# A change to a kernel

A Trainium2 kernel in raw Bass. Each change is traced through the code before it is run; then its result is given, and at the end why.

## The inputs

The reference program's inputs, by name, type and shape:

~~~text
L0_attn_hidden_states: float32 [8, 512, 128]
L0_attn_W_in: float32 [128, 256]
L0_attn_W_xproj: float32 [128, 40]
L0_attn_W_dt: float32 [8, 128]
L0_attn_b_dt: float32 [128]
L0_attn_A_log: float32 [128, 16]
L0_attn_D: float32 [128]
L0_attn_W_out: float32 [256, 128]
L0_attn_K_x: float32 [128, 1, 4]
L0_attn_b_x: float32 [128]
L0_attn_K_z: float32 [128, 1, 4]
L0_attn_b_z: float32 [128]
L0_ffn_router_w: float32 [16, 128]
L0_ffn_bias: float32 [16]
L0_ffn_gate_w: float32 [16, 128, 128]
L0_ffn_up_w: float32 [16, 128, 128]
L0_ffn_down_w: float32 [16, 128, 128]
L0_ffn_sh_gate_w: float32 [128, 256]
L0_ffn_sh_up_w: float32 [128, 256]
L0_ffn_sh_down_w: float32 [256, 128]
~~~

## The kernel

This version passes the check below. Parts that the changes do not touch are left out, as marked.

~~~python
import numpy as np
import concourse.bass as bass
from concourse import mybir
from collections import namedtuple
from contextlib import ExitStack
FP32 = mybir.dt.float32
F32R = mybir.dt.float32r
ALU = mybir.AluOpType
ACT = mybir.ActivationFunctionType
AX = mybir.AxisListType
P = 128
D = 128
BATCH, SEQ = 8, 512
TT = SEQ // P
E, NSH = 16, 2
NE = E + NSH
BLOCKS = BATCH * NE
GROUPS, TOP_EXPERTS, TOP_GROUPS = 4, 4, 2
EPG = E // GROUPS
ROUTE_SCALE = 2.5
NS, RANK, TAPS = 16, 8, 4
EPS = 1e-5
LAG = 4
ACTS = 3
C_SLOTS = 8
PARTS = 2
PAIRS = NS // 2
ALL_PAIRS = BATCH * PAIRS
RING = 4
SUM_LAG = 3
LOG1P = ((1.009357526868805, 1.1060679102671753), (-0.08225465651132796, 3.2574848537500833),
         (-1.4247416849819245, 2.7021171047885773), (-2.3216944609803276, 0.4324090385033215))
LOG1P_SCALE = 0.00523258431847857
def need(eng, sem, n):
    if n > 0:
        eng.wait_ge(sem, n)
class Steps:
    def __init__(self, eng, sem, base):
        self.eng, self.sem, self.base, self.n = eng, sem, base, 0
    def do(self, ins):
        ins.then_inc(self.sem, 1)
        self.n += 1
    def settle(self):
        need(self.eng, self.sem, self.base + self.n)
def program(nc, x_in, w_in, w_xproj, w_dt, b_dt, a_log, d_skip, w_out, k_x, b_x, k_z, b_z,
            router_w, route_bias, gate_w, up_w, down_w, sh_gate_w, sh_up_w, sh_down_w, out):
    ctx = ExitStack()
    with ctx:
        def sb(name, shape, dt=FP32):
            return ctx.enter_context(nc.sbuf_tensor(name, shape, dt))
        x_sb = sb("x_sb", [P, BATCH, TT, D])
        ident = sb("ident", [P, P])
        w_hi = sb("w_hi", [P, NE, 3, P], F32R)
        w_lo = sb("w_lo", [P, NE, 3, P], F32R)
        stage = sb("stage", [P, NE, 3, P])
        xn = sb("xn", [P, 2, TT, D])
        stats = sb("stats", [P, 2, TT, 6])
        mean_var = sb("mean_var", [P, 2, TT, 2])
        var_eps = sb("var_eps", [P, 2, TT])
        minus_half = sb("minus_half", [P, 2, TT])
        rstd = sb("rstd", [P, 2, TT])
        shift = sb("shift", [P, 2, TT])
        bank = [ctx.enter_context(nc.psum_tensor(f"bank{n}", [P, 2, SEQ], FP32)) for n in range(4)]
        router_sb = sb("router_sb", [P, E])
        bias_sb = sb("bias_sb", [P, E])
        sel_n_row = sb("sel_n_row", [P, NS])
        before = sb("before", [P, GROUPS, GROUPS])
        same_tile = sb("same_tile", [P, 2 * TT, E])
        xt = sb("xt", [P, 2, SEQ])
        x_parts = sb("x_parts", [P, 2, 2, SEQ], F32R)
        x_hi, x_lo = x_parts[:, :, 0], x_parts[:, :, 1]
        sg = sb("sg", [P, 2, SEQ])
        act = sb("act", [P, ACTS, SEQ])
        with nc.sbuf_tensor("states", [P, 2, 2, SEQ], FP32) as states:
            pass
        act_hi = sb("act_hi", [P, LAG, SEQ], F32R)
        with nc.sbuf_tensor("z_third", [P, SEQ], FP32) as z_third:
# ... lines 78 to 82 left out
        c_dram = nc.dram_tensor("c_dram", (2, BATCH, E, SEQ), FP32, kind="Internal").ap()
        c2_dram = nc.dram_tensor("c2_dram", (BATCH, NS, SEQ), FP32, kind="Internal").ap()
# ... lines 85 to 128 left out
        norm = Norm(nc, ctx, shared)
# ... lines 130 to 132 left out
        f1.after, f2.mamba = mamba, mamba
        with nc.Block() as block:
            @block.sync
            def _(sp):
                setup.load(sp)
                f1.load_weights_of_rows(sp)
                mamba.load_c(sp)
                f2.load_weights_of_rows(sp)
# ... lines 141 to 180 left out
            def _(dve):
# ... lines 182 to 184 left out
                for g, _ in enumerate(f1.dve_blocks(dve)):
                    if g in (4, 8):
                        setup.dve_low_part(dve, 2 + g // 4)
                    if g in HEAD_DVE:
                        next(head)
                front = f2.dve_front_pieces(dve)
# ... lines 191 to 201 left out
                f2.dve_last(dve, f2.misc)
            @block.tensor
            def _(pe):
                f1.pe_front(pe)
# ... lines 206 to 210 left out
                        next(head)
                mamba.pe_between(pe)
                front = f2.pe_front_pieces(pe)
                for g, _ in enumerate(mamba.pe_pairs(pe)):
                    if g in FRONT_PE:
                        next(front)
                tail = mamba.pe_tail(pe)
                next(tail)
                for g, _ in enumerate(f2.pe_blocks(pe)):
                    if g == 0:
                        next(tail)
                        next(tail)
                    if g == 1:
                        next(tail)
                f2.pe_last(pe)
HEAD_DVE = (101, 102, 104, 126, 127, 129, 134, 135, 136, 137)
HEAD_POOL = (102, 127, 129)
HEAD_ACT = (105, 106, 109, 113, 117, 120, 124, 125, 128, 131, 132, 133, 135, 137)
HEAD_PE = (108, 111, 112, 115, 116, 119, 122, 123, 127, 130, 133, 134)
FRONT_DVE = {41: 1, 43: 1, 45: 1, 54: 2, 55: 2, 56: 2, 57: 2, 58: 2, 59: 1, 60: 1, 61: 1}
FRONT_POOL = (44, 58)
FRONT_ACT = (46, 48, 50, 52, 54, 56, 62)
FRONT_PE = (49, 51, 52, 61)
class Setup:
    CHUNKS = [(0, NSH), (NSH, 6), (6, 10), (10, 14), (14, NE)]
    SELECTS = 1 + PARTS
    def __init__(self, nc, ctx, m):
        self.nc, self.m = nc, m
        def sem(name):
            return ctx.enter_context(nc.semaphore(name))
        self.x_loaded = [sem("x_first"), sem("x_second"), sem("x_rest")]
        self.router_loaded, self.bias_loaded, self.small_loaded = (
            sem("router_loaded"), sem("bias_loaded"), sem("small_loaded"))
        self.experts_loaded = [sem(f"experts_loaded{n}") for n in range(len(self.CHUNKS))]
        self.idents, self.selects, self.consts, self.halves = (
            sem("idents"), sem("selects"), sem("consts"), sem("halves"))
        self.selector_done, self.edges = sem("selector_done"), sem("edges")
        self.hi_done, self.lo_done = sem("hi_done"), [sem(f"lo_done{n}") for n in range(len(self.CHUNKS))]
        self.taps_done, self.xp_pe, self.xp_act = sem("taps_done"), sem("xp_pe"), sem("xp_act")
        self.a_step = sem("a_step")
    def load(self, sp):
        m = self.m
        x_sb, stage, x_in = m["x_sb"], m["stage"], m["x_in"]
        def load_x(a, b, done):
            sp.dma_start(x_sb[:, a:b], x_in[a:b].rearrange("b (t p) d -> p b t d", p=P)).then_inc(done, 16)
        load_x(0, 1, self.x_loaded[0])
        sp.dma_start(m["router_sb"][:, :], m["router_w"]).then_inc(self.router_loaded, 16)
        for n, ((a, b), done) in enumerate(zip(self.CHUNKS, self.experts_loaded)):
            if a == 0:
                srcs = (m["sh_gate_w"].rearrange("d (q f) -> d q f", q=NSH),
                        m["sh_up_w"].rearrange("d (q f) -> d q f", q=NSH),
# ... lines 262 to 275 left out
                 (m["w_bc"][:, 0], m["w_xproj"][:, RANK:]), (m["w_bc"][:, 1], m["w_xproj"][:, RANK:]),
                 (m["w_out_sb"][:, :, :], m["w_out"].rearrange("(h c) d -> c h d", h=2)),
                 (m["b_x_sb"][:, :], m["b_x"]), (m["b_z_sb"][:, :], m["b_z"]), (m["b_dt_sb"][:, :], m["b_dt"]),
                 (m["d_sb"][:, :], m["d_skip"]), (m["a_log_sb"][:, :], m["a_log"])]
        for dst, src in small:
            sp.dma_start(dst, src).then_inc(self.small_loaded, 16)
        self.small = 16 * len(small)
    def wait_small(self, eng):
        eng.wait_ge(self.small_loaded, self.small)
    def wait_row(self, eng, row):
        eng.wait_ge(self.x_loaded[min(row, 2)], 16)
    def pool_first(self, pool):
        nc, m = self.nc, self.m
        nc.gpsimd.memset(m["ident"][:], 0.0).then_inc(self.idents, 1)
        nc.gpsimd.memset(m["before"][:], 1.0).then_inc(self.idents, 1)
        nc.gpsimd.memset(m["minus_half"][:], -0.5).then_inc(self.halves, 1)
        pool.wait_ge(self.halves, 1)
        pool.wait_ge(self.idents, 2)
        nc.gpsimd.affine_select(out=m["ident"][:], in_=m["ident"][:], compare_op=ALU.not_equal, fill=1.0, base=0,
                                pattern=[[-1, P]], channel_multiplier=1).then_inc(self.idents, 1)
        nc.gpsimd.affine_select(out=m["before"][:], in_=m["before"][:], compare_op=ALU.is_gt, fill=0.0, base=0,
                                pattern=[[1, GROUPS], [-1, GROUPS]], channel_multiplier=0).then_inc(self.idents, 1)
        steps = Steps(pool, self.selects, 0)
        row = m["sel_n_row"]
        steps.do(nc.gpsimd.memset(row[:], 0.0))
        for part in range(PARTS):
            steps.settle()
            steps.do(nc.gpsimd.affine_select(out=row[:], in_=row[:], compare_op=ALU.not_equal, fill=1.0,
                                             base=-part * 2 * NS, pattern=[[-1, NS]], channel_multiplier=1))
        assert steps.n == self.SELECTS
        for v in (m["x_pad"][:, 0:1], m["x_pad"][:, SEQ + 1:SEQ + TAPS - 1], m["bc_parts"][:].bitcast(FP32)):
            nc.gpsimd.memset(v, 0.0).then_inc(self.edges, 1)
    def low_part(self, engine, queue, n):
        a, b = self.CHUNKS[n]
        flat = lambda v: v[:, a:b].rearrange("p e n c -> p (e n c)")
        queue.wait_ge(self.hi_done, n + 1)
        engine.tensor_tensor(flat(self.m["w_lo"]), flat(self.m["stage"]),
                             flat(self.m["w_hi"]).bitcast(FP32), ALU.subtract).then_inc(self.lo_done[n], 1)
    def pool_low_parts(self, pool):
        for n in (1, 2):
            self.low_part(self.nc.gpsimd, pool, n)
    def dve_low_part(self, dve, n):
        self.low_part(self.nc.vector, dve, n)
    def pe_wait_parts(self, pe, k):
        for n, (a, _) in enumerate(self.CHUNKS):
            if k == a:
                pe.wait_ge(self.lo_done[n], 1)
    def act_high_parts(self, ae, n):
        a, b = self.CHUNKS[n]
        ae.wait_ge(self.experts_loaded[n], 48)
        self.nc.scalar.activation(self.m["w_hi"][:, a:b], self.m["stage"][:, a:b], ACT.Copy
                                  ).then_inc(self.hi_done, 1)
    def act_selector(self, ae):
        m = self.m
        ae.wait_ge(self.selects, self.SELECTS)
        self.nc.scalar.activation(m["sel_n"][:], m["sel_n_row"][:], ACT.Copy).then_inc(self.selector_done, 1)
    def pool_taps(self, pool, n):
        m = self.m
        h, k = divmod(n, TAPS)
        self.wait_small(pool)
        self.nc.gpsimd.tensor_tensor(m["w_tap"][:, h, k, :], m["w_in_sb"][:, h, :], m["taps_row"][:, h, :, k],
                                     ALU.mult).then_inc(self.taps_done, 1)
    def dve_consts(self, dve):
        nc, m = self.nc, self.m
        zero = Steps(dve, self.consts, 0)
        zero.do(nc.vector.memset(m["same_tile"][:], 1.0))
        for n, (a, b) in enumerate(LOG1P):
            if n == len(LOG1P) - 1:
                b *= LOG1P_SCALE
            zero.do(nc.vector.memset(m["log_consts"][:, 2 * n:2 * n + 1], a))
            zero.do(nc.vector.memset(m["log_consts"][:, 2 * n + 1:2 * n + 2], b))
        zero.settle()
        zero.do(nc.vector.memset(m["same_tile"][:, :, 0:1], 0.0))
        zero.settle()
    def pe_delta_weight(self, pe, step, f1):
        nc, m = self.nc, self.m
        if step == 0:
            self.wait_small(pe)
            f1.onto_misc(pe, self.xp_act, 1)
            nc.tensor.transpose(f1.misc[0:RANK, 0:P], m["w_xp"][:, 0:RANK], m["ident"][:, :]).then_inc(self.xp_pe, 1)
        else:
            f1.onto_misc(pe, self.xp_act, 2)
            nc.tensor.matmul(f1.misc[:, 0:P], m["w_xp_t"][:, :], m["w_dt_sb"][:, :], start=True,
                             stop=True).then_inc(self.xp_pe, 1)
    def act_delta_weight(self, ae, step, misc):
        nc, m = self.nc, self.m
        ae.wait_ge(self.xp_pe, step + 1)
        dst, src = (m["w_xp_t"][:, :], misc[0:RANK, 0:P]) if step == 0 else (m["w_delta"][:, :], misc[:, 0:P])
        nc.scalar.activation(dst, src, ACT.Copy).then_inc(self.xp_act, 1)
    def act_decay_rates(self, ae):
        nc, m = self.nc, self.m
        self.wait_small(ae)
        nc.scalar.activation(m["a_neg"][:, :], m["a_log_sb"][:, :], ACT.Exp).then_inc(self.a_step, 1)
        ae.wait_ge(self.a_step, 1)
        nc.scalar.mul(m["a_neg"][:, :], m["a_neg"][:, :], -1.0).then_inc(self.a_step, 1)
class Norm:
    ROW_STEPS = 2 * TT
    def __init__(self, nc, ctx, m):
        self.nc, self.m = nc, m
        def sem(name):
            return ctx.enter_context(nc.semaphore(f"norm_{name}"))
        self.step, self.mv_ready, self.var_ready, self.rstd_ready = (
            sem("step"), sem("mv_ready"), sem("var_ready"), sem("rstd_ready"))
        self.shift_ready, self.xn_ready, self.xt_ready = sem("shift_ready"), sem("xn_ready"), sem("xt_ready")
    def dve_stats(self, dve, r):
        nc, m = self.nc, self.m
        q, steps = r % 2, Steps(dve, self.step, r * TT)
        for t in range(TT):
            steps.do(nc.vector.bn_stats(m["stats"][:, q, t, :], m["x_sb"][:, r % BATCH, t, :]))
    def dve_aggregate(self, dve, r):
        nc, m = self.nc, self.m
        dve.wait_ge(self.step, (r + 1) * TT)
        for t in range(TT):
            last = nc.vector.bn_aggr(m["mean_var"][:, r % 2, t, :], m["stats"][:, r % 2, t, :])
        last.then_inc(self.mv_ready, 1)
    def pool_root(self, pool, r, rows):
        nc, m = self.nc, self.m
        q = slice(r % 2, r % 2 + rows)
        pool.wait_ge(self.mv_ready, r + rows)
        need(pool, self.xn_ready, r - 2 + rows)
        nc.gpsimd.tensor_scalar(m["var_eps"][:, q, :], m["mean_var"][:, q, :, 1], EPS, None, ALU.add
                                ).then_inc(self.var_ready, rows)
        pool.wait_ge(self.var_ready, r + rows)
        nc.gpsimd.tensor_tensor(m["rstd"][:, q, :], m["var_eps"][:, q, :], m["minus_half"][:, q, :], ALU.pow
                                ).then_inc(self.rstd_ready, rows)
    def dve_shift(self, dve, r, rows):
        nc, m = self.nc, self.m
        q = slice(r % 2, r % 2 + rows)
        dve.wait_ge(self.rstd_ready, r + rows)
        nc.vector.scalar_tensor_tensor(m["shift"][:, q, :], m["mean_var"][:, q, :, 0], -1.0, m["rstd"][:, q, :],
                                       ALU.mult, ALU.mult).then_inc(self.shift_ready, rows)
    def act_apply(self, ae, r):
        nc, m = self.nc, self.m
        q = r % 2
        ae.wait_ge(self.shift_ready, r + 1)
        need(ae, self.xt_ready, r - 1)
        for t in range(TT):
            last = nc.scalar.activation(m["xn"][:, q, t, :], m["x_sb"][:, r % BATCH, t, :], ACT.Identity,
                                        scale=m["rstd"][:, q, t:t + 1], bias=m["shift"][:, q, t:t + 1])
        last.then_inc(self.xn_ready, 1)
    def pe_transpose(self, pe, r, dst):
        nc, m = self.nc, self.m
        pe.wait_ge(self.xn_ready, r + 1)
        for t in range(TT):
            last = nc.tensor.transpose(dst[:, t * P:(t + 1) * P], m["xn"][:, r % 2, t, :], m["ident"][:, :])
        last.then_inc(self.xt_ready, 1)
Prep = namedtuple("Prep", "apply turn copy logits scores route comb_turn comb_copy")
SLOW = Prep((6, 7), (8, 10), (9, 11), 13, 14, {15 + n: 1 for n in range(13)}, (30, 32), (31, 33))
QUICK = Prep((5, 6), (7, 9), (8, 10), 12, 13, {14 + n: 2 for n in range(7)}, (23, 25), (24, 26))
class Ffn:
    FIRST_STEPS, ROUTE_STEPS = 27, 25
    PAIRED = {2: 9, 4: 37, 6: 73}, {2: 1, 4: 37, 6: 73}
    def __init__(self, nc, ctx, m, p, setup, norm, c_dram, out):
        self.nc, self.m, self.p, self.setup, self.norm = nc, m, p, setup, norm
        self.c_dram, self.out, self.first = c_dram, out, p * 2 * BATCH
        bank = m["bank"]
        self.h_bank, self.u_bank, self.s_bank = bank[0], bank[1], bank[2]
        self.acc, self.misc = bank[3][:, 0, :], bank[3][:, 1, :]
        self.misc_reader = None
        self.mamba = self.after = None
        def sem(name):
            return ctx.enter_context(nc.semaphore(f"f{p + 1}_{name}"))
# ... lines 438 to 448 left out
        self.route_step = sem("route_step")
        self.stored = sem("stored") if out is not None else None
        self.spread_ready = sem("spread_ready") if out is None else None
        self.scratch = self.s_bank[:, 1, :] if out is None else self.acc
    def route_score(self, r, rows):
        nt = rows * TT
        if r == 0:
            return self.scratch[:, 0:nt * E].rearrange("p (t e) -> p t e", t=nt)
        return self.m["score"][:, TT * (r % 2):TT * (r % 2) + nt]
    def step_of(self, g):
        for r, at in reversed(self.PAIRED[self.p].items()):
            if at <= g < at + 2 * NE:
                return r, g - at
        return None, None
    def steps_of(self, r):
        return QUICK if self.p == 0 and r == 2 else SLOW
    def rows_before(self, r):
        if self.p:
            return r // 2
        return r if r < 2 else 1 + r // 2
    def load_weights_of_rows(self, sp):
        m = self.m
        rows = None if self.out is None else self.out.rearrange("b (t p) d -> b p t d", p=P)
        def store_row(r):
            sp.wait_ge(self.ct_copied, r + 1)
            sp.dma_start(self.c_dram[r], m["c_rows"][0:E, r % 2, :]).then_inc(self.ct_stored, 16)
        store_row(0)
        for r in range(BATCH):
            sp.wait_ge(self.ct_stored, 16 * (r + 1))
            for e in range(2 if self.p == 0 and r == 0 else 0, E):
# ... lines 479 to 485 left out
                if rows is not None and r and e == E - 4:
                    sp.wait_ge(self.x_added, r)
                    sp.dma_start(rows[r - 1], m["x_sb"][:, r - 1]).then_inc(self.stored, 16)
            if r == 0 or r % 2 and r + 1 < BATCH:
                store_row(r + 1)
        if rows is not None:
            sp.wait_ge(self.x_added, BATCH)
            sp.dma_start(rows[BATCH - 1], m["x_sb"][:, BATCH - 1]).then_inc(self.stored, 16)
            sp.wait_ge(self.stored, 16 * BATCH)
    def pool_low_x(self, pool, r):
        m, q = self.m, r % 2
        pool.wait_ge(self.x_hi_ready, r + 1)
        self.nc.gpsimd.tensor_tensor(m["x_lo"][:, q], m["xt"][:, q], m["x_hi"][:, q].bitcast(FP32),
                                     ALU.subtract).then_inc(self.x_lo_ready, 1)
    def pool_front(self, pool):
        self.norm.pool_root(pool, self.first, 1)
        self.norm.pool_root(pool, self.first + 1, 1)
        self.pool_low_x(pool, 0)
    def pool_front_pieces(self, pool):
        self.norm.pool_root(pool, self.first, 2)
        yield
        self.pool_low_x(pool, 0)
        yield
# ... lines 509 to 525 left out
    def act_copy_xt(self, ae, r):
        nc, m = self.nc, self.m
        ae.wait_ge(self.norm.xt_ready, self.first + r + 1)
        need(ae, self.x_lo_ready, r - 1)
        nc.scalar.activation(m["xt"][:, r % 2], self.misc, ACT.Copy).then_inc(self.xt_copied, 1)
    def act_high_x(self, ae, r):
        nc, m = self.nc, self.m
        ae.wait_ge(self.xt_copied, r + 1)
        nc.scalar.activation(m["x_hi"][:, r % 2], m["xt"][:, r % 2], ACT.Copy).then_inc(self.x_hi_ready, 1)
    def act_scores(self, ae, r, rows):
        nc, m = self.nc, self.m
        b, tiles = self.rows_before(r), slice(TT * (r % 2), TT * (r % 2 + rows))
        flat = lambda v: v[:, tiles].rearrange("p t e -> p (t e)")
        ae.wait_ge(self.logits_ready, b + 1)
        nc.scalar.activation(flat(m["th"]), self.misc[:, 0:rows * TT * E], ACT.Tanh, scale=0.5
                             ).then_inc(self.tanh_ready, 1)
        ae.wait_ge(self.tanh_ready, b + 1)
        nc.scalar.activation(self.route_score(r, rows).rearrange("p t e -> p (t e)"), flat(m["th"]), ACT.Copy, scale=0.5, bias=0.5
                             ).then_inc(self.score_ready, 1)
    def act_copy_ct(self, ae, r):
        nc, m = self.nc, self.m
        ae.wait_ge(self.ct_ready, r + 1)
        need(ae, self.ct_stored, 16 * (r - 1))
        nc.scalar.activation(m["c_rows"][0:E, r % 2], self.misc[0:E, :], ACT.Copy).then_inc(self.ct_copied, 1)
    def act_read_acc(self, ae, i):
        ae.wait_ge(self.down_done, (i + 1) * NE)
        need(ae, self.ot_ready, i)
        self.nc.scalar.activation(self.m["out_t"][:, :], self.acc, ACT.Copy, scale=0.5).then_inc(self.acc_read, 1)
    def act_front(self, ae):
        norm, setup = self.norm, self.setup
        self.nc.scalar.preload_act_table_set("silu_and_others")
        norm.act_apply(ae, self.first)
        self.act_copy_xt(ae, 0)
        self.act_high_x(ae, 0)
        setup.act_high_parts(ae, 0)
        self.act_scores(ae, 0, 1)
        norm.act_apply(ae, self.first + 1)
        setup.act_high_parts(ae, 1)
    def act_front_pieces(self, ae):
        norm = self.norm
# ... lines 566 to 582 left out
        nc, m, norm = self.nc, self.m, self.norm
# ... lines 584 to 633 left out
    def act_last(self, ae):
        self.act_read_acc(ae, BATCH - 1)
    def dve_route(self, dve, r, rows):
        nc, m = self.nc, self.m
        b, nt = self.rows_before(r), rows * TT
# ... lines 639 to 682 left out
        s.do(nc.vector.tensor_tensor(g_ge, g_ge, m["before"][:].unsqueeze(1).broadcast_to([P, nt, GROUPS, GROUPS]),
                                     ALU.mult))
# ... lines 685 to 739 left out
    def dve_front(self, dve):
        norm, setup = self.norm, self.setup
        for r in range(2):
            setup.wait_row(dve, r)
            norm.dve_stats(dve, r)
            norm.dve_aggregate(dve, r)
            norm.dve_shift(dve, r, 1)
        setup.dve_low_part(dve, 0)
        dve.wait_ge(setup.bias_loaded, 16)
        dve.wait_ge(setup.idents, 4)
        for _ in self.dve_route(dve, 0, 1):
            pass
    def dve_front_pieces(self, dve):
        norm = self.norm
        for r in range(2):
            norm.dve_stats(dve, self.first + r)
            norm.dve_aggregate(dve, self.first + r)
            yield
        norm.dve_shift(dve, self.first, 2)
        yield
        yield from self.dve_route(dve, 0, 2)
    def dve_add(self, dve, i, src):
        m = self.m
        dve.wait_ge(self.ot_ready, i + 1)
        self.nc.vector.tensor_tensor(m["x_sb"][:, i], m["x_sb"][:, i], src.rearrange("p (t d) -> p t d", t=TT),
                                     ALU.add).then_inc(self.x_added, 1)
    def dve_last(self, dve, src):
        self.dve_add(dve, BATCH - 1, src)
    def dve_blocks(self, dve):
        nc, m, norm = self.nc, self.m, self.norm
# ... lines 770 to 814 left out
    def onto_misc(self, pe, sem, n):
        if self.misc_reader:
            pe.wait_ge(*self.misc_reader)
        self.misc_reader = sem, n
    def pe_transpose_xn(self, pe, r):
        self.onto_misc(pe, self.xt_copied, r + 1)
        self.norm.pe_transpose(pe, self.first + r, self.misc)
    def pe_logits(self, pe, r, rows):
        nc, m = self.nc, self.m
        self.onto_misc(pe, self.tanh_ready, self.rows_before(r) + 1)
        pe.wait_ge(self.xt_copied, r + rows)
        for n in range(rows * TT):
            q, t = (r + n // TT) % 2, n % TT
            last = nc.tensor.matmul(self.misc[:, n * E:(n + 1) * E], m["xt"][:, q, t * P:(t + 1) * P],
                                    m["router_sb"][:, :], start=True, stop=True)
        last.then_inc(self.logits_ready, 1)
    def pe_transpose_comb(self, pe, r):
        nc, m = self.nc, self.m
        self.onto_misc(pe, self.ct_copied, r + 1)
        pe.wait_ge(self.comb_ready, self.rows_before(r) + 1)
        for t in range(TT):
            last = nc.tensor.transpose(self.misc[0:E, t * P:(t + 1) * P], m["comb"][:, TT * (r % 2) + t, :],
                                       m["ident"][:, :])
        last.then_inc(self.ct_ready, 1)
    def pe_spread_first(self, pe):
        self.onto_misc(pe, self.w_done, 1)
        pe.wait_ge(self.ct_copied, 1)
        for e, dst in enumerate((self.misc, self.acc)):
            self.nc.tensor.matmul(dst, self.m["ident"][0:E, e:e + 1].broadcast_to([E, P]),
                                  self.m["c_rows"][0:E, 0, :], start=True, stop=True).then_inc(self.spread_ready, 1)
    def pe_down(self, pe, j):
        nc, m = self.nc, self.m
        i, k = divmod(j, NE)
        pe.wait_ge(self.lo_ready, j + 1)
        if k == 0:
            need(pe, self.acc_read, i)
            if self.p == 0 and i == 0:
                pe.wait_ge(self.w_done, 2)
            if self.mamba and i == 0:
                pe.wait_ge(self.mamba.rows_copied, 2 * BATCH)
        hi, lo = m["w_hi"][:, k, 2, :], m["w_lo"][:, k, 2, :]
        first, last = k == 0, k == NE - 1
        nc.tensor.matmul(self.acc, hi, m["act_hi"][:, j % LAG], start=first, stop=False, skip_group_check=True)
        nc.tensor.matmul(self.acc, lo, m["act_hi"][:, j % LAG], start=False, stop=False, skip_group_check=True)
        nc.tensor.matmul(self.acc, hi, m["act_lo"][:, j % LAG], start=False, stop=last,
                         skip_group_check=True).then_inc(self.down_done, 1)
    def pe_transpose_out(self, pe, i, dst):
        nc, m = self.nc, self.m
        pe.wait_ge(self.acc_read, i + 1)
        for t in range(TT):
            last = nc.tensor.transpose(dst[:, t * P:(t + 1) * P], m["out_t"][:, t * P:(t + 1) * P], m["ident"][:, :])
        last.then_inc(self.ot_ready, 1)
    def pe_product(self, pe, dst, n, g):
        nc, m = self.nc, self.m
        i, k = divmod(g, NE)
        x_hi, x_lo = m["x_hi"][:, i % 2], m["x_lo"][:, i % 2]
        if k == 0:
            pe.wait_ge(self.x_hi_ready, i + 1)
        nc.tensor.matmul(dst, m["w_hi"][:, k, n, :], x_hi, start=True, stop=False)
        nc.tensor.matmul(dst, m["w_lo"][:, k, n, :], x_hi, start=False, stop=False)
        if k == 0:
            pe.wait_ge(self.x_lo_ready, i + 1)
        return nc.tensor.matmul(dst, m["w_hi"][:, k, n, :], x_lo, start=False, stop=True)
    def pe_front(self, pe):
        pe.wait_ge(self.setup.idents, 4)
        self.pe_transpose_xn(pe, 0)
        pe.wait_ge(self.setup.router_loaded, 16)
        self.pe_logits(pe, 0, 1)
    def pe_front_pieces(self, pe):
        mamba = self.mamba
        pe.wait_ge(mamba.soft_act, mamba.SQUARES + (BATCH - 2) * mamba.ACT_SOFT + 2)
        self.pe_transpose_xn(pe, 0)
        yield
        self.pe_transpose_xn(pe, 1)
        yield
        self.pe_logits(pe, 0, 2)
        yield
        self.pe_transpose_comb(pe, 0)
        yield
    def pe_blocks(self, pe):
        for i in range(BATCH):
            for k in range(NE):
# ... lines 897 to 899 left out
                if self.mamba and g == 0:
                    pe.wait_ge(self.mamba.scan_done, ALL_PAIRS - 1)
                need(pe, self.sg_ready, g - 1)
                self.pe_product(pe, self.h_bank[:, g % 2], 0, g).then_inc(self.h_ready, 1)
                if i and k < LAG:
                    self.pe_down(pe, g - LAG)
                if self.mamba and g == 0:
                    pe.wait_ge(self.mamba.scan_done, ALL_PAIRS)
                need(pe, self.act_ready, g - 1)
                self.pe_product(pe, self.u_bank[:, g % 2], 1, g).then_inc(self.u_ready, 1)
                if k >= LAG:
# ... lines 911 to 933 left out
    def pe_last(self, pe):
        for j in range(BLOCKS - LAG, BLOCKS):
            self.pe_down(pe, j)
        self.onto_misc(pe, self.x_added, BATCH)
        self.pe_transpose_out(pe, BATCH - 1, self.misc)
class Mamba:
    ACT_SOFT, POOL_SOFT = 11, 5
    SQUARES = 7
    SOFT_PIECES = (0, 0, 0, 2, 2, 2, 0, 0)
    def __init__(self, nc, ctx, m, setup, norm, c_dram, f1):
        self.nc, self.m, self.setup, self.norm, self.c_dram, self.f1 = nc, m, setup, norm, c_dram, f1
# ... lines 945 to 954 left out
        last = room[:, (RING + 2) * size:(RING + 2) * size + SEQ]
# ... lines 956 to 960 left out
        def sem(name):
            return ctx.enter_context(nc.semaphore(f"mb_{name}"))
# ... lines 963 to 972 left out
    def state(self, g):
        n = g % RING
        if n >= 2:
            return self.staged[:, n - 2]
        return self.m["states"][:, n]
    def load_c(self, sp):
        m = self.m
        for i in range(BATCH):
# ... lines 981 to 983 left out
            for n in range(PAIRS):
                g = i * PAIRS + n
                if g < RING:
                    sp.wait_ge(self.f1.w_done, BATCH * E - C_SLOTS + 2 * g + 2)
                need(sp, self.mul_done, g - RING + 1)
                slot = m["c_ring"][:, 2 * (n % RING):2 * (n % RING) + 2, :]
                sp.dma_start(slot.rearrange("p s l -> p (s l)"),
                             self.c_dram[i, 2 * n:2 * n + 2].rearrange("s l -> (s l)").partition_broadcast(P)
                             ).then_inc(self.c_loaded[n % RING], 16)
    def pool_low_rows(self, pool, r):
        pool.wait_ge(self.rows_copied, 2 * (r + 1))
        low = self.m["bc_parts"][0:2 * NS, r % 2, :]
        self.nc.gpsimd.tensor_tensor(low, self.bc_rows[0:2 * NS, :], low.bitcast(FP32),
                                     ALU.subtract).then_inc(self.parts_ready, 1)
    def pool_soft(self, pool, r):
        nc, m, q = self.nc, self.m, r % 2
        _, relu, e, factors = self.soft_bufs
        count = Steps(pool, self.soft_mul, r * self.POOL_SOFT)
        for n, factor in enumerate(factors):
            pool.wait_ge(self.soft_act, self.SQUARES + r * self.ACT_SOFT - len(factors) + n + 1)
            count.settle()
            count.do(nc.gpsimd.tensor_tensor(e, e, factor, ALU.mult))
            yield
        count.settle()
        count.do(nc.gpsimd.tensor_tensor(m["delta"][:, q], e, relu, ALU.add))
        assert count.n == self.POOL_SOFT
        yield
        count.settle()
        nc.gpsimd.tensor_tensor(m["du"][:, q], m["delta"][:, q], m["u"][:, r % 3], ALU.mult).then_inc(self.du_ready, 1)
        yield
    def pool_head(self, pool):
        self.norm.pool_root(pool, BATCH, 2)
        yield
        self.norm.pool_root(pool, BATCH + 2, 2)
        yield
        self.pool_low_rows(pool, 0)
        yield
    def pool_pairs(self, pool):
        nc, m = self.nc, self.m
        for i in range(BATCH):
            softening = self.pool_soft(pool, i + 1)
            for n in range(PAIRS):
                g = i * PAIRS + n
                if i + 1 < BATCH:
                    if n == 1:
                        self.pool_low_rows(pool, i + 1)
                    for _ in range(self.SOFT_PIECES[n]):
                        next(softening)
                if n == 2 and i % 2 and i + 3 < BATCH:
                    self.norm.pool_root(pool, BATCH + i + 3, 2)
                pool.wait_ge(self.c_loaded[n % RING], 16 * (g // RING + 1))
                pool.wait_ge(self.scan_done, g + 1)
                nc.gpsimd.tensor_tensor(self.state(g), self.state(g), m["c_ring"][:, 2 * (n % RING):2 * (n % RING) + 2],
                                        ALU.mult).then_inc(self.mul_done, 1)
                yield
    def act_copy_xt(self, ae, r, src):
        ae.wait_ge(self.norm.xt_ready, BATCH + r + 1)
        need(ae, self.conv_z, r)
        self.nc.scalar.activation(self.m["x_pad"][:, 1:SEQ + 1], src, ACT.Copy).then_inc(self.xt_copied, 1)
    def act_raw(self, ae, r, h, src):
        ae.wait_ge(self.conv_z if h else self.conv_x, r + 1)
        dst = self.z_rows[r] if h else self.m["u"][:, r]
        self.nc.scalar.activation(dst, src, ACT.Copy).then_inc(self.raw_copied, 1)
    def act_gelu_first_u(self, ae):
        m = self.m
        ae.wait_ge(self.raw_copied, 3)
        self.nc.scalar.activation(m["u"][:, 0:2], m["u"][:, 0:2], ACT.Gelu, bias=m["b_x_sb"][:, 0:1]).then_inc(self.u_gated, 2)
        self.nc.scalar.preload_act_table_set("silu_and_others")
# ... lines 1052 to 1064 left out
    def act_parts(self, ae, r, src):
        nc, m = self.nc, self.m
        ae.wait_ge(self.bc_ready, r + 1)
        if r == 0:
            ae.wait_ge(self.f1.ct_stored, 16 * BATCH)
        need(ae, self.parts_ready, r)
        need(ae, self.c_stored, 16 * r)
        nc.scalar.activation(m["bc_parts"][0:4 * NS, r % 2, :], src[0:4 * NS, :], ACT.Copy
                             ).then_inc(self.rows_copied, 1)
        nc.scalar.activation(self.bc_rows[0:4 * NS, :], src[0:4 * NS, :], ACT.Copy).then_inc(self.rows_copied, 1)
    def act_soft(self, ae, r, src, then=None):
        nc, m = self.nc, self.m
        absolute, relu, e, factors = self.soft_bufs if r else self.first_bufs
        s = Steps(ae, self.soft_act, self.SQUARES + (r - 1) * self.ACT_SOFT if r else 0)
        ae.wait_ge(self.dt_ready, r + 1)
        need(ae, self.du_ready, r)
        s.do(nc.scalar.activation(absolute, src, ACT.Abs, bias=m["b_dt_sb"][:, 0:1]))
        s.do(nc.scalar.activation(relu, src, ACT.Relu, bias=m["b_dt_sb"][:, 0:1]))
# ... lines 1083 to 1103 left out
    def act_decays(self, ae, g):
        nc, m = self.nc, self.m
        i, n = divmod(g, PAIRS)
        need(ae, self.scan_done, g - RING + 1)
        if n == 0:
            ae.wait_ge(self.soft_mul, (i + 1) * self.POOL_SOFT)
        if g < RING:
            ae.wait_ge(self.zeroed, 1 if g < RING - 1 else 2)
        for s in range(2):
            nc.scalar.activation(self.decay[:, g % RING, s, 1:SEQ], m["delta"][:, i % 2, 1:SEQ], ACT.Exp,
                                 scale=m["a_neg"][:, 2 * n + s:2 * n + s + 1]).then_inc(self.decay_ready, 1)
# ... lines 1115 to 1170 left out
    def dve_head(self, dve):
        nc, m, norm = self.nc, self.m, self.norm
        norm.dve_stats(dve, BATCH)
        norm.dve_aggregate(dve, BATCH)
        nc.vector.memset(self.decay[:, 0:RING - 1, :, 0:1], 0.0).then_inc(self.zeroed, 1)
        yield
        norm.dve_stats(dve, BATCH + 1)
        norm.dve_aggregate(dve, BATCH + 1)
        yield
        norm.dve_shift(dve, BATCH, 2)
        yield
        norm.dve_stats(dve, BATCH + 2)
        norm.dve_aggregate(dve, BATCH + 2)
        yield
        norm.dve_stats(dve, BATCH + 3)
        norm.dve_aggregate(dve, BATCH + 3)
        yield
        norm.dve_shift(dve, BATCH + 2, 2)
        yield
        _, relu, e, squares = self.first_bufs
        count = Steps(dve, self.soft_mul, 0)
        dve.wait_ge(self.soft_act, self.SQUARES)
        for n, ((_, b), square) in enumerate(zip(LOG1P, squares)):
            count.settle()
            count.do(nc.vector.scalar_tensor_tensor(e, square, b, e, ALU.add, ALU.mult))
            if n % 2:
                yield
        count.settle()
        count.do(nc.vector.scalar_tensor_tensor(m["delta"][:, 0], e, LOG1P_SCALE, relu, ALU.mult, ALU.add))
        assert count.n == self.POOL_SOFT
        yield
        count.settle()
        nc.vector.tensor_tensor(m["du"][:, 0], m["delta"][:, 0], m["u"][:, 0], ALU.mult).then_inc(self.du_ready, 1)
        nc.vector.memset(self.decay[:, RING - 1, :, 0:1], 0.0).then_inc(self.zeroed, 1)
        yield
    def dve_input(self, dve, g):
        nc, m = self.nc, self.m
        i, n = divmod(g, PAIRS)
        if n == 0:
            dve.wait_ge(self.du_ready, i + 1)
        dve.wait_ge(self.b_ready, g + 1)
        b = self.b_bank[g % 2][:]
        nc.vector.tensor_tensor(b, m["du"][:, i % 2].unsqueeze(1).broadcast_to([P, 2, SEQ]), b,
                                ALU.mult).then_inc(self.in_done, 1)
    def dve_skip_term(self, dve, i):
        m = self.m
        dve.wait_ge(self.sum_done, (i + 1) * PAIRS)
        need(dve, self.out_ready, i)
        self.nc.vector.scalar_tensor_tensor(m["y_sb"][:, :], m["u"][:, i % 3], m["d_sb"][:, 0:1], self.y_acc, ALU.mult,
                                            ALU.add).then_inc(self.y_ready, 1)
    def dve_add(self, dve, i):
        m = self.m
        dve.wait_ge(self.out_ready, i + 1)
        self.nc.vector.tensor_tensor(m["x_sb"][:, i], m["x_sb"][:, i], self.misc.rearrange("p (t d) -> p t d", t=TT),
                                     ALU.add).then_inc(self.x_added, 1)
    def dve_pairs(self, dve):
        nc, norm = self.nc, self.norm
        self.setup.wait_small(dve)
        flat = lambda v: v.rearrange("p s l -> p (s l)")
        self.dve_input(dve, 0)
        for i in range(BATCH):
            for n in range(PAIRS):
                g = i * PAIRS + n
                dve.wait_ge(self.decay_ready, 2 * g + 2)
                dve.wait_ge(self.in_done, g + 1)
                need(dve, self.sum_done, g - RING + 1)
                if g < 2:
                    dve.wait_ge(self.f1.down_done, BLOCKS - 2 + 2 * g)
                nc.vector.tensor_tensor_scan(flat(self.state(g)), flat(self.decay[:, g % RING]),
                                             flat(self.b_bank[g % 2][:]), 0.0, ALU.mult, ALU.add
                                             ).then_inc(self.scan_done, 1)
                if g + 1 < ALL_PAIRS:
                    self.dve_input(dve, g + 1)
                if i % 2 and i + 3 < BATCH:
                    if n in (0, 1):
                        norm.dve_stats(dve, BATCH + i + 3 + n)
                        norm.dve_aggregate(dve, BATCH + i + 3 + n)
                    if n == 3:
                        norm.dve_shift(dve, BATCH + i + 3, 2)
                if i and n == 2:
                    self.dve_skip_term(dve, i - 1)
                if i and n == 5:
                    self.dve_add(dve, i - 1)
                yield
    def dve_tail(self, dve):
        self.dve_skip_term(dve, BATCH - 1)
        self.dve_add(dve, BATCH - 1)
        yield
    def pe_conv(self, pe, r, h, taps, dst):
        nc, m = self.nc, self.m
        pe.wait_ge(self.xt_copied, r + 1)
        for k in taps:
            last = nc.tensor.matmul(dst, m["w_tap"][:, h, k, :], m["x_pad"][:, k:k + SEQ],
                                    start=(k == 0), stop=(k == TAPS - 1))
        if TAPS - 1 in taps:
            last.then_inc(self.conv_z if h else self.conv_x, 1)
    def pe_bc(self, pe, r, dst):
        m = self.m
        pe.wait_ge(self.u_gated, r + 1)
        self.nc.tensor.matmul(dst[0:4 * NS, :], m["w_bc"][:].rearrange("p a b -> p (a b)"), m["u"][:, r % 3],
                              start=True, stop=True).then_inc(self.bc_ready, 1)
    def pe_delta(self, pe, r, dst):
        m = self.m
        self.nc.tensor.matmul(dst, m["w_delta"][:, :], m["u"][:, r % 3], start=True,
                              stop=True).then_inc(self.dt_ready, 1)
    def pe_spread(self, pe, g):
        m = self.m
        i, n = divmod(g, PAIRS)
        need(pe, self.scan_done, g - 1)
        if n == 0:
            pe.wait_ge(self.parts_ready, i + 1)
        for s in range(2):
            last = self.nc.tensor.matmul(self.b_bank[g % 2][:, s, :], m["sel_n"][:, 2 * n + s:2 * n + s + 1].broadcast_to([P, P]),
                                         m["bc_parts"][:, i % 2, :], start=True, stop=True)
        last.then_inc(self.b_ready, 1)
    def pe_add_states(self, pe, g):
        i, n = divmod(g, PAIRS)
        if g == 0:
            pe.wait_ge(self.f1.x_added, BATCH)
        if n == 0:
            need(pe, self.y_ready, i)
        pe.wait_ge(self.mul_done, g + 1)
        for s in range(2):
            last = self.nc.tensor.matmul(self.y_acc, self.m["ident"][:, :], self.state(g).rearrange(
                "p s l -> p s l")[:, s, :], start=(n == 0 and s == 0), stop=(n == PAIRS - 1 and s == 1), skip_group_check=True)
        last.then_inc(self.sum_done, 1)
    def pe_project_out(self, pe, i, tiles):
        nc, m = self.nc, self.m
        pe.wait_ge(self.y_ready, i + 1)
        pe.wait_ge(self.z_gated, i + 1)
        for t in tiles:
            cols = slice(t * P, (t + 1) * P)
            nc.tensor.matmul(self.misc[:, cols], m["y_sb"][:, cols], m["w_out_sb"][:, 0, :], start=True, stop=False)
            last = nc.tensor.matmul(self.misc[:, cols], self.z_rows[i % 3][:, cols], m["w_out_sb"][:, 1, :], start=False,
                                    stop=True)
        if TT - 1 in tiles:
            last.then_inc(self.out_ready, 1)
    def pe_first_conv(self, pe, r, h):
        self.f1.onto_misc(pe, self.raw_copied, 2 * r + h + 1)
        self.pe_conv(pe, r, h, [0, 1], self.f1.misc)
        yield
        self.pe_conv(pe, r, h, [2, 3], self.f1.misc)
        yield
# ... lines 1314 to 1382 left out
    def pe_tail(self, pe):
        for g in range(ALL_PAIRS - SUM_LAG, ALL_PAIRS):
            self.pe_add_states(pe, g)
            yield
        pe.wait_ge(self.x_added, BATCH - 1)
        self.pe_project_out(pe, BATCH - 1, range(TT))
        yield
_INS = ["L0_attn_hidden_states", "L0_attn_W_in", "L0_attn_W_xproj", "L0_attn_W_dt", "L0_attn_b_dt",
# ... lines 1391 to 1393 left out
_COLUMNS = {"L0_attn_b_dt", "L0_attn_D", "L0_attn_b_x", "L0_attn_b_z"}
def kernel(**inputs):
# ... lines 1396 to 1399 left out
    for name in _INS:
# ... lines 1401 to 1403 left out
        elif name in ("L0_attn_K_x", "L0_attn_K_z"):
# ... lines 1405 to 1409 left out
        args.append(nc.dram_tensor(f"in_{name}", a.shape, mybir.dt.from_np(a.dtype), kind="ExternalInput").ap())
    args.append(nc.dram_tensor("out_0", (BATCH, SEQ, D), FP32, kind="ExternalOutput").ap())
# ... lines 1412 to 1415 left out
~~~

## The check

Each version is built for the chip and then run in the instruction-level simulator with its race detector on. The run must end, and the outputs must be finite and agree with the reference within bounds. A version can fail by a data race, a semaphore race, a deadlock, NaN or inf, wrong values, a read of memory that it has not written, or a refusal by the build. The simulator fills memory that was never written with NaN and refuses most reads of bytes that still belong to an earlier tile.

## Change 1, to the kernel above

~~~diff
--- before.py
+++ after.py
@@ -28,6 +28,8 @@
 ALL_PAIRS = BATCH * PAIRS
 RING = 4
 SUM_LAG = 3
+NORMS = 4
+WARM_UP = 16
 LOG1P = ((1.009357526868805, 1.1060679102671753), (-0.08225465651132796, 3.2574848537500833),
          (-1.4247416849819245, 2.7021171047885773), (-2.3216944609803276, 0.4324090385033215))
 LOG1P_SCALE = 0.00523258431847857
@@ -55,11 +57,9 @@
         stage = sb("stage", [P, NE, 3, P])
         xn = sb("xn", [P, 2, TT, D])
         stats = sb("stats", [P, 2, TT, 6])
-        mean_var = sb("mean_var", [P, 2, TT, 2])
-        var_eps = sb("var_eps", [P, 2, TT])
-        minus_half = sb("minus_half", [P, 2, TT])
-        rstd = sb("rstd", [P, 2, TT])
-        shift = sb("shift", [P, 2, TT])
+        mean_var = sb("mean_var", [P, NORMS, TT, 2])
+        rstd = sb("rstd", [P, NORMS, TT])
+        shift = sb("shift", [P, NORMS, TT])
         bank = [ctx.enter_context(nc.psum_tensor(f"bank{n}", [P, 2, SEQ], FP32)) for n in range(4)]
         router_sb = sb("router_sb", [P, E])
         bias_sb = sb("bias_sb", [P, E])
@@ -223,8 +223,8 @@
                     if g == 1:
                         next(tail)
                 f2.pe_last(pe)
-HEAD_DVE = (101, 102, 104, 126, 127, 129, 134, 135, 136, 137)
-HEAD_POOL = (102, 127, 129)
+HEAD_DVE = (101, 102, 104, 126, 127, 129, 134, 135, 136, 137, 138, 139, 141)
+HEAD_POOL = (102, 127, 129, 140)
 HEAD_ACT = (105, 106, 109, 113, 117, 120, 124, 125, 128, 131, 132, 133, 135, 137)
 HEAD_PE = (108, 111, 112, 115, 116, 119, 122, 123, 127, 130, 133, 134)
 FRONT_DVE = {41: 1, 43: 1, 45: 1, 54: 2, 55: 2, 56: 2, 57: 2, 58: 2, 59: 1, 60: 1, 61: 1}
@@ -242,8 +242,7 @@
         self.router_loaded, self.bias_loaded, self.small_loaded = (
             sem("router_loaded"), sem("bias_loaded"), sem("small_loaded"))
         self.experts_loaded = [sem(f"experts_loaded{n}") for n in range(len(self.CHUNKS))]
-        self.idents, self.selects, self.consts, self.halves = (
-            sem("idents"), sem("selects"), sem("consts"), sem("halves"))
+        self.idents, self.selects, self.consts = sem("idents"), sem("selects"), sem("consts")
         self.selector_done, self.edges = sem("selector_done"), sem("edges")
         self.hi_done, self.lo_done = sem("hi_done"), [sem(f"lo_done{n}") for n in range(len(self.CHUNKS))]
         self.taps_done, self.xp_pe, self.xp_act = sem("taps_done"), sem("xp_pe"), sem("xp_act")
@@ -288,8 +287,6 @@
         nc, m = self.nc, self.m
         nc.gpsimd.memset(m["ident"][:], 0.0).then_inc(self.idents, 1)
         nc.gpsimd.memset(m["before"][:], 1.0).then_inc(self.idents, 1)
-        nc.gpsimd.memset(m["minus_half"][:], -0.5).then_inc(self.halves, 1)
-        pool.wait_ge(self.halves, 1)
         pool.wait_ge(self.idents, 2)
         nc.gpsimd.affine_select(out=m["ident"][:], in_=m["ident"][:], compare_op=ALU.not_equal, fill=1.0, base=0,
                                 pattern=[[-1, P]], channel_multiplier=1).then_inc(self.idents, 1)
@@ -374,9 +371,9 @@
         self.nc, self.m = nc, m
         def sem(name):
             return ctx.enter_context(nc.semaphore(f"norm_{name}"))
-        self.step, self.mv_ready, self.var_ready, self.rstd_ready = (
-            sem("step"), sem("mv_ready"), sem("var_ready"), sem("rstd_ready"))
+        self.step, self.mv_ready, self.rstd_ready = sem("step"), sem("mv_ready"), sem("rstd_ready")
         self.shift_ready, self.xn_ready, self.xt_ready = sem("shift_ready"), sem("xn_ready"), sem("xt_ready")
+        self.first_tiles = sem("first_tiles")
     def dve_stats(self, dve, r):
         nc, m = self.nc, self.m
         q, steps = r % 2, Steps(dve, self.step, r * TT)
@@ -386,37 +383,41 @@
         nc, m = self.nc, self.m
         dve.wait_ge(self.step, (r + 1) * TT)
         for t in range(TT):
-            last = nc.vector.bn_aggr(m["mean_var"][:, r % 2, t, :], m["stats"][:, r % 2, t, :])
+            last = nc.vector.bn_aggr(m["mean_var"][:, r % NORMS, t, :], m["stats"][:, r % 2, t, :])
         last.then_inc(self.mv_ready, 1)
     def pool_root(self, pool, r, rows):
         nc, m = self.nc, self.m
-        q = slice(r % 2, r % 2 + rows)
+        q = slice(r % NORMS, r % NORMS + rows)
         pool.wait_ge(self.mv_ready, r + rows)
-        need(pool, self.xn_ready, r - 2 + rows)
-        nc.gpsimd.tensor_scalar(m["var_eps"][:, q, :], m["mean_var"][:, q, :, 1], EPS, None, ALU.add
-                                ).then_inc(self.var_ready, rows)
-        pool.wait_ge(self.var_ready, r + rows)
-        nc.gpsimd.tensor_tensor(m["rstd"][:, q, :], m["var_eps"][:, q, :], m["minus_half"][:, q, :], ALU.pow
+        need(pool, self.xn_ready, r - NORMS + rows)
+        nc.gpsimd.tensor_scalar(m["rstd"][:, q, :], m["mean_var"][:, q, :, 1], EPS, -0.5, ALU.add, ALU.pow
                                 ).then_inc(self.rstd_ready, rows)
     def dve_shift(self, dve, r, rows):
         nc, m = self.nc, self.m
-        q = slice(r % 2, r % 2 + rows)
+        q = slice(r % NORMS, r % NORMS + rows)
         dve.wait_ge(self.rstd_ready, r + rows)
         nc.vector.scalar_tensor_tensor(m["shift"][:, q, :], m["mean_var"][:, q, :, 0], -1.0, m["rstd"][:, q, :],
                                        ALU.mult, ALU.mult).then_inc(self.shift_ready, rows)
     def act_apply(self, ae, r):
         nc, m = self.nc, self.m
-        q = r % 2
+        q = r % NORMS
         ae.wait_ge(self.shift_ready, r + 1)
         need(ae, self.xt_ready, r - 1)
         for t in range(TT):
-            last = nc.scalar.activation(m["xn"][:, q, t, :], m["x_sb"][:, r % BATCH, t, :], ACT.Identity,
+            last = nc.scalar.activation(m["xn"][:, r % 2, t, :], m["x_sb"][:, r % BATCH, t, :], ACT.Identity,
                                         scale=m["rstd"][:, q, t:t + 1], bias=m["shift"][:, q, t:t + 1])
+            if r == 0 and t < TT - 1:
+                last.then_inc(self.first_tiles, 1)
         last.then_inc(self.xn_ready, 1)
     def pe_transpose(self, pe, r, dst):
         nc, m = self.nc, self.m
-        pe.wait_ge(self.xn_ready, r + 1)
+        if r:
+            pe.wait_ge(self.xn_ready, r + 1)
         for t in range(TT):
+            if r == 0 and t < TT - 1:
+                pe.wait_ge(self.first_tiles, t + 1)
+            elif r == 0:
+                pe.wait_ge(self.xn_ready, 1)
             last = nc.tensor.transpose(dst[:, t * P:(t + 1) * P], m["xn"][:, r % 2, t, :], m["ident"][:, :])
         last.then_inc(self.xt_ready, 1)
 Prep = namedtuple("Prep", "apply turn copy logits scores route comb_turn comb_copy")
@@ -877,6 +878,9 @@
         return nc.tensor.matmul(dst, m["w_hi"][:, k, n, :], x_lo, start=False, stop=True)
     def pe_front(self, pe):
         pe.wait_ge(self.setup.idents, 4)
+        for _ in range(WARM_UP):
+            self.nc.tensor.matmul(self.h_bank[:, 0, 0:P], self.m["ident"][:, :], self.m["ident"][:, :], start=True,
+                                  stop=True)
         self.pe_transpose_xn(pe, 0)
         pe.wait_ge(self.setup.router_loaded, 16)
         self.pe_logits(pe, 0, 1)
@@ -1018,6 +1022,8 @@
         yield
         self.pool_low_rows(pool, 0)
         yield
+        self.norm.pool_root(pool, BATCH + 4, 2)
+        yield
     def pool_pairs(self, pool):
         nc, m = self.nc, self.m
         for i in range(BATCH):
@@ -1029,8 +1035,8 @@
                         self.pool_low_rows(pool, i + 1)
                     for _ in range(self.SOFT_PIECES[n]):
                         next(softening)
-                if n == 2 and i % 2 and i + 3 < BATCH:
-                    self.norm.pool_root(pool, BATCH + i + 3, 2)
+                if n == 2 and i == 3:
+                    self.norm.pool_root(pool, BATCH + 6, 2)
                 pool.wait_ge(self.c_loaded[n % RING], 16 * (g // RING + 1))
                 pool.wait_ge(self.scan_done, g + 1)
                 nc.gpsimd.tensor_tensor(self.state(g), self.state(g), m["c_ring"][:, 2 * (n % RING):2 * (n % RING) + 2],
@@ -1202,6 +1208,12 @@
         count.settle()
         nc.vector.tensor_tensor(m["du"][:, 0], m["delta"][:, 0], m["u"][:, 0], ALU.mult).then_inc(self.du_ready, 1)
         nc.vector.memset(self.decay[:, RING - 1, :, 0:1], 0.0).then_inc(self.zeroed, 1)
+        yield
+        for r in (BATCH + 4, BATCH + 5):
+            norm.dve_stats(dve, r)
+            norm.dve_aggregate(dve, r)
+            yield
+        norm.dve_shift(dve, BATCH + 4, 2)
         yield
     def dve_input(self, dve, g):
         nc, m = self.nc, self.m
@@ -1241,7 +1253,7 @@
                                              ).then_inc(self.scan_done, 1)
                 if g + 1 < ALL_PAIRS:
                     self.dve_input(dve, g + 1)
-                if i % 2 and i + 3 < BATCH:
+                if i == 3:
                     if n in (0, 1):
                         norm.dve_stats(dve, BATCH + i + 3 + n)
                         norm.dve_aggregate(dve, BATCH + i + 3 + n)
~~~

### Trace

1. The hunks in order.
 - Constants `NORMS = 4` and `WARM_UP = 16`.
 - Buffers: `mean_var`, `rstd`, `shift` go from 2 to 4 slots. `var_eps` and `minus_half` go away.
 - `HEAD_DVE` gains 138, 139, 141 and `HEAD_POOL` gains 140.
 - `Setup`: semaphore `halves`, the `minus_half` memset and its wait go away.
 - `Norm.__init__`: `var_ready` goes and `first_tiles` comes.
 - `dve_aggregate`, `pool_root`, `dve_shift`, `act_apply`: slot index `r % NORMS`. The root is one `tensor_scalar` with add and pow, and the `xn_ready` bound becomes `r - NORMS + rows`.
 - `act_apply` and `pe_transpose`: row 0 is handed over tile by tile.
 - `pe_front`: 16 matmuls into `h_bank[:, 0, 0:P]`.
 - `pool_head`, `pool_pairs`, `dve_head`, `dve_pairs`: rows 12 and 13 move from pair row i=1 into the head. Rows 14 and 15 stay at i=3.

2. Buffers. Old bytes per partition: `mean_var` 64 and four of 32, so 192. New: 128 + 64 + 64 = 256. The growth is 64 bytes, and the total cannot be formed because other allocations are left out. The dictionary `shared` is also left out. No printed line still reads `var_eps`, `minus_half`, `halves` or `var_ready`.

3. Removed waits. `pool.wait_ge(self.halves, 1)` was there for the `minus_half` memset. `pool.wait_ge(self.idents, 2)` remains, and two memsets plus two selects still bring `idents` to 4. The `var_ready` wait guarded a read of `var_eps` on the same engine. With a single instruction there is no intermediate buffer left to guard.

4. The new root: `tensor_scalar(rstd, mean_var[..., 1], EPS, -0.5, ALU.add, ALU.pow)`. Both operands are in SBUF, so GpSimd may touch them, and both are shaped [P, rows, 4]. The old code already ran `tensor_scalar` with add and `tensor_tensor` with pow on this engine, in fp32. The Trainium skill does not say whether pow is allowed as the second op of a scalar instruction. Nothing printed forbids it, and the value is (var + eps)^-0.5 as before.

5. Slots. Norm rows are 0–7 for the first FFN, 8–15 for mamba, 16–23 for the second FFN. Can `slice(r % 4, r % 4 + rows)` run past 4? Two-row calls visible here start at 8, 10, 12, 14, 16, and `PAIRED` holds 2, 4, 6, so starts are 0 or 2. Single-row calls are at 0 and 1. The slice stays inside.

6. Is the reuse of `rstd` and `shift` guarded? Row 12 takes slots 0 and 1, last read by `act_apply` of rows 8 and 9. `need(pool, self.xn_ready, 12 - 4 + 2)` waits for 10, which is rows 0–9 applied. `dve_shift(12, 2)` waits `rstd_ready` 14, which follows that pool wait, so `shift` is covered too. Row 2: bound 0, untouched slots 2 and 3. Row 14: bound 12, rows 10 and 11. Row 16: bound 14, rows 12 and 13. Each bound equals the last reader of the slot.

7. Reuse of `mean_var`. `bn_aggr` of row 12 writes slot 0, read earlier by `pool_root(8, 2)` and `dve_shift(8, 2)`. That shift waited `rstd_ready` 10, after the pool read, and stands earlier on the Vector queue than `bn_stats(12)`, whose `step` increments `dve_aggregate` of row 12 waits for before it writes. Likewise shift(12) stands in the head before aggregate(16). `stats` keeps 2 slots, written and read only by VectorE: `bn_stats(12)` comes after the wait for `step` 48 in `dve_aggregate` of row 11, and that counts `bn_stats(11)`, issued after `bn_aggr(10)`.

8. Counter order. `step` has base `r * TT`, so rows must come in order. In the head: 8, 9, 10, 11, then 12 at g=138 and 13 at 139. At i=3, `BATCH + i + 3 + n` gives 14 and 15, followed by shift(14) at n=3. Row 12 waits `step` >= 52 and row 13 waits 56. No row is lost or repeated: the old condition `i % 2 and i + 3 < BATCH` held only for i=1 and 3.

9. Generator lengths. `dve_head` yields after stats 8, 9, shift 8, stats 10, 11, shift 10 (six), then after n=1, n=3, delta and du (ten), then stats 12, stats 13 and shift 12 (thirteen). `HEAD_DVE` has thirteen entries. `pool_head` yields four times and `HEAD_POOL` has four entries. Do the indices exist? `BLOCKS` is 144, so 141 lies inside if the block loops yield once per block; those bodies are partly left out.

10. Deadlock around the moved steps. Pool at 140 waits `mv_ready` 14, given by Vector at 139, and `xn_ready` 10. Vector at 141 waits `rstd_ready` 14 from Pool at 140. Could `xn_ready` 10 depend on something later? The old `pool_root(10, 2)` already needed `xn_ready` >= 10 at Pool index 127, and the old Vector shift(10) at 129 waited on it. So rows 8 and 9 are applied without needing any Vector step past 129. Vector through 139 would have to need Pool work after 140 for a cycle, and no printed line shows that.

11. At i=3, n=2 Pool waits `mv_ready` 16. Vector issues aggregate 15 at pair 25, before its pair 26, and the products for pairs up to 25 are already queued on Pool. `xn_ready` 12 is weaker than the old 14. The later Vector shift at pair 27 follows Pool's root at pair 26. No cycle.

12. Data moved earlier: stats of rows 12 and 13 read `x_sb[:, 4]` and `x_sb[:, 5]`. Are the first FFN's additions there by g=138? Row 5 ends at block 107, and its last `pe_down` goes out by g=111 (`if i and k < LAG`). The addition is on VectorE itself, but its place in `dve_blocks` is left out. If it comes before `bn_stats(11)`, the wait for `step` 48 in `dve_aggregate` of row 11 would cover it; a landing after block 138 would be more than a whole row late. Mamba's own additions to those rows come in `dve_pairs`, afterwards, as the statistics need.

13. Tile handover for row 0. ScalarE increments `first_tiles` after t=0, 1, 2 and `xn_ready` after t=3, one increment each. PE waits 1, 2, 3, then `xn_ready` 1. All increments come from one engine, which the Trainium skill describes as strict FIFO, so the wait for t+1 means tile t. Other rows keep `xn_ready >= r + 1`. Row 0 is reached only through `pe_transpose(pe, 0, ...)`, and ScalarE reads `misc` only after `xt_ready`, which comes after the fourth transpose.

14. Warm-up. `ident` is complete at `idents` 4, which is waited first. Each matmul is fp32, 128 by 128, output 512 bytes inside one PSUM bank, start and stop set. Does anyone else use `h_bank[:, 0]` at that time? The first FFN's `scratch` is `s_bank`, and transposes and logits use `misc`. The first product at g=0 begins with `start=True` over all 512 columns, from the same engine. The Trainium skill states that MATMULs start and complete in program order, so the writes are ordered and no leftover is accumulated. `h_ready` is not incremented by the warm-up.

15. Weighing. No fault follows from the printed lines. The riskiest new access is the overwrite of `rstd` and `shift` slots 0 and 1 for row 12 inside the head, closed by `need(pool, self.xn_ready, r - NORMS + rows)`. What remains open is the fused pow on GpSimd and the left-out block loops (yield counts and place of the row 5 addition). The forecast is that the version passes.

Verdict before the run: it passes the check (chance of passing: 88 in 100).

### Result

The version was refused by the build.

~~~text
AssertionError: tensor_scalar on nc.gpsimd: op0=add and op1=pow must each be one of bypass, add, subtract, mult, max, min, is_equal, is_gt, is_ge, is_le, is_lt, the Pool engine's TENSOR_SCALAR op set (neuron-cc: NCC_IXCG966 "Instruction engine check failed (Pool)"; a bit-vector op pair is a Vector-engine-only form there, NCC_IBIR766). not_equal and the bit-vector ops run on nc.vector.tensor_scalar; divide, pow, mod and abs_max on neither engine's tensor_scalar
  line 141, in program: @block.gpsimd
  line 144, in _: f1.pool_front(pool)
  line 502, in pool_front: self.norm.pool_root(pool, self.first, 1)
  line 393, in pool_root: nc.gpsimd.tensor_scalar(m["rstd"][:, q, :], m["mean_var"][:, q, :, 1], EPS, -0.5, ALU.add, ALU.pow
~~~

## Trying a fix

The message refuses `op0=add and op1=pow` in `tensor_scalar` on `nc.gpsimd`, from the first call `self.norm.pool_root(pool, self.first, 1)`. Its list of permitted Pool ops contains `add` but no `pow`, and it rules `pow` out of `tensor_scalar` on the Vector engine too. The fused line with `EPS, -0.5, ALU.add, ALU.pow` set this off. The version that passed ran the add as `tensor_scalar` and the power as `tensor_tensor` with `minus_half`. The repair tried here supplies that second form, a tensor of -0.5, and a completion wait between the two Pool instructions. The power can work in place on `rstd`, so `var_eps` stays away; two rows of `minus_half` serve every slot. The four slots, the moved rows and the tile handover stay. No other printed `tensor_scalar` carries `pow`.

~~~diff
--- before.py
+++ after.py
@@ -61,4 +61,5 @@
         rstd = sb("rstd", [P, NORMS, TT])
         shift = sb("shift", [P, NORMS, TT])
+        minus_half = sb("minus_half", [P, 2, TT])
         bank = [ctx.enter_context(nc.psum_tensor(f"bank{n}", [P, 2, SEQ], FP32)) for n in range(4)]
         router_sb = sb("router_sb", [P, E])
@@ -244,4 +245,5 @@
         self.experts_loaded = [sem(f"experts_loaded{n}") for n in range(len(self.CHUNKS))]
         self.idents, self.selects, self.consts = sem("idents"), sem("selects"), sem("consts")
+        self.halves = sem("halves")
         self.selector_done, self.edges = sem("selector_done"), sem("edges")
         self.hi_done, self.lo_done = sem("hi_done"), [sem(f"lo_done{n}") for n in range(len(self.CHUNKS))]
@@ -288,4 +290,6 @@
         nc.gpsimd.memset(m["ident"][:], 0.0).then_inc(self.idents, 1)
         nc.gpsimd.memset(m["before"][:], 1.0).then_inc(self.idents, 1)
+        nc.gpsimd.memset(m["minus_half"][:], -0.5).then_inc(self.halves, 1)
+        pool.wait_ge(self.halves, 1)
         pool.wait_ge(self.idents, 2)
         nc.gpsimd.affine_select(out=m["ident"][:], in_=m["ident"][:], compare_op=ALU.not_equal, fill=1.0, base=0,
@@ -375,4 +379,5 @@
         self.shift_ready, self.xn_ready, self.xt_ready = sem("shift_ready"), sem("xn_ready"), sem("xt_ready")
         self.first_tiles = sem("first_tiles")
+        self.var_ready = sem("var_ready")
     def dve_stats(self, dve, r):
         nc, m = self.nc, self.m
@@ -391,5 +396,8 @@
         pool.wait_ge(self.mv_ready, r + rows)
         need(pool, self.xn_ready, r - NORMS + rows)
-        nc.gpsimd.tensor_scalar(m["rstd"][:, q, :], m["mean_var"][:, q, :, 1], EPS, -0.5, ALU.add, ALU.pow
+        nc.gpsimd.tensor_scalar(m["rstd"][:, q, :], m["mean_var"][:, q, :, 1], EPS, None, ALU.add
+                                ).then_inc(self.var_ready, rows)
+        pool.wait_ge(self.var_ready, r + rows)
+        nc.gpsimd.tensor_tensor(m["rstd"][:, q, :], m["rstd"][:, q, :], m["minus_half"][:, 0:rows, :], ALU.pow
                                 ).then_inc(self.rstd_ready, rows)
     def dve_shift(self, dve, r, rows):
~~~

Both instructions return to forms that the passing version built. `var_ready` orders the in-place power after the add, and the existing `xn_ready` bound covers both writes of `rstd`; `dve_shift` still waits for `rstd_ready`, which only the power increments. `minus_half` costs 32 bytes per partition and two semaphores come back, against totals that are partly left out. The build stopped before the head schedule, so a fault in the moved rows could still appear, but the printed waits support them. Chance of passing: 86 in 100.

The patched version passed the check.

The run confirms that the build accepts the add and the in-place power, and that the moved rows, tile handover and warm-up pass beside them; no hunk was tested alone, and the patched version was not run on a chip. The patch cures the fault. It gives up the single-instruction root and the removal of `minus_half`, `halves` and `var_ready` with their waits. No other printed place needs mending.

## Why change 1 failed

The rule that decides comes from the build's message: each engine's `tensor_scalar` has its own op set, and an op that `tensor_tensor` takes on that engine is not thereby admitted. Shapes, slots and semaphore values play no part. Before the change the root's `tensor_scalar` carried one op, `ALU.add`, and the exponent came from a tensor through `tensor_tensor`, so the refused pair was never built.

On a chip. The build refuses this version, so no program exists and nothing reaches a chip.

The trace in hindsight. Step 4 went wrong. It stopped at the right instruction and asked whether pow may be the second op, then closed with "Nothing printed forbids it". It took two legal forms, `tensor_scalar` with add and `tensor_tensor` with pow, as support for a third. Legality there belongs to the pair of instruction form and op, so neither precedent covers `tensor_scalar` with pow.

The printed code held a warning. The passing kernel kept a `minus_half` buffer filled with a constant, a memset, the semaphores `halves` and `var_ready` and two waits, all to raise to a constant power that one scalar operand would have expressed. That makes a missing scalar form likely, though the op set itself is not printed in the kernel.

Step 3 listed those removals only as waits that had lost their purpose. Step 15 named the pow as open but ranked the slot reuse above it. The slot bounds, row order and yield counts of steps 5, 6, 8 and 9 hold, and the patched version keeps those lines.

To carry over. When a change moves an op into another instruction form, as here where two GpSimd instructions become one `tensor_scalar`, check each op against that form's own op set on the engine that runs it; `pow` in a `tensor_tensor` does not vouch for it. A constant tensor kept where a scalar would do is a reason to suspect that the scalar form is refused.
